# A change to a kernel

A Trainium2 kernel in raw Bass for eight cores. Each change is traced through the code before it is run; then its result is given, and at the end why.

## The inputs

From the reference program:

~~~python
kernel_name = 'mk_sandwich_d1_jaxref_1024_9bad88'
def setup_inputs(seed: int = 0):
    np.random.seed(seed)
    _w = jnp.asarray
    def _L0_attn_setup():
        import jax, jax.numpy as jnp
        import numpy as np
        B, S, D = (4, 2048, 1024)
        DK, DV = (1024, 1024)
        key = jax.random.key(seed)
        ks = jax.random.split(key, 5)
        x = jax.random.normal(ks[0], (B, S, D), dtype=jnp.float32)
        scale = 1.0 / np.sqrt(D)
        Wq = jax.random.normal(ks[1], (D, DK), dtype=jnp.float32) * scale
        Wk = jax.random.normal(ks[2], (D, DK), dtype=jnp.float32) * scale
        Wv = jax.random.normal(ks[3], (D, DV), dtype=jnp.float32) * scale
        Wo = jax.random.normal(ks[4], (DV, DV), dtype=jnp.float32) * (1.0 / np.sqrt(DV))
        return {'x': x, 'Wq': Wq, 'Wk': Wk, 'Wv': Wv, 'Wo': Wo}
    _L0_attn_in = _L0_attn_setup()
    def _L0_ffn_setup():
        import jax, jax.numpy as jnp
        import numpy as np
        GROUP = 16
        EPS = 1e-05
        def _dequant(q, scale):
            w = q.astype(jnp.float32) / 7.5 - 1.0
            return w * jnp.repeat(scale, GROUP, axis=1)
        def _qlora_linear(x, q, scale, bias, la, lb):
            w = _dequant(q, scale)
            base = jnp.einsum('btd,od->bto', x, w) + bias
            lora = jnp.einsum('btr,or->bto', jnp.einsum('btd,rd->btr', x, la), lb)
            return base + lora
        def _layernorm(x, g, b):
            mu = jnp.mean(x, axis=-1, keepdims=True)
            var = jnp.mean(jnp.square(x - mu), axis=-1, keepdims=True)
            return (x - mu) * jax.lax.rsqrt(var + EPS) * g + b
        key = jax.random.key(seed)
        ks = jax.random.split(key, 6)
        D, R, B, T = (1024, 32, 8, 4096)
        x = jax.random.normal(ks[0], (B, T, D), dtype=jnp.float32)
        qweights = jax.random.randint(ks[1], (6, D, D), 0, 16, dtype=jnp.int32)
        scales = jax.random.uniform(ks[2], (6, D, D // GROUP), dtype=jnp.float32)
        biases = jax.random.normal(ks[3], (6, D), dtype=jnp.float32) * 0.02
        lora_a = jax.random.normal(ks[4], (6, R, D), dtype=jnp.float32) * 0.02
        lora_b = jax.random.normal(ks[5], (6, D, R), dtype=jnp.float32) * 0.02
        ln_gamma = jnp.ones((3, D), dtype=jnp.float32)
        ln_beta = jnp.zeros((3, D), dtype=jnp.float32)
        return {'x': x, 'qweights': qweights, 'scales': scales, 'biases': biases, 'lora_a': lora_a, 'lora_b': lora_b, 'ln_gamma': ln_gamma, 'ln_beta': ln_beta}
    _L0_ffn_in = _L0_ffn_setup()
    _d = {
        "L0_attn_x": _L0_attn_in["x"],
        "L0_attn_Wq": _L0_attn_in["Wq"],
        "L0_attn_Wk": _L0_attn_in["Wk"],
        "L0_attn_Wv": _L0_attn_in["Wv"],
        "L0_attn_Wo": _L0_attn_in["Wo"],
        "L0_ffn_qweights": _L0_ffn_in["qweights"],
        "L0_ffn_scales": _L0_ffn_in["scales"],
        "L0_ffn_biases": _L0_ffn_in["biases"],
        "L0_ffn_lora_a": _L0_ffn_in["lora_a"],
        "L0_ffn_lora_b": _L0_ffn_in["lora_b"],
        "L0_ffn_ln_gamma": _L0_ffn_in["ln_gamma"],
        "L0_ffn_ln_beta": _L0_ffn_in["ln_beta"],
    }
    _x0 = _d["L0_attn_x"]
    _d["L0_attn_x"] = jax.random.normal(jax.random.fold_in(jax.random.key(seed), 1), (8, 4096, 1024), dtype=_x0.dtype)
    del _x0
    return _d
~~~

## The kernel

This version passes the check below. Parts that the changes do not touch are left out, as marked.

~~~python
import numpy as np
import ml_dtypes
import concourse.bass as bass
import concourse.mybir as mybir
from concourse.bass_utils import run_bass_kernel_spmd
from contextlib import ExitStack
F32 = mybir.dt.float32
BF16 = mybir.dt.bfloat16
I32 = mybir.dt.int32
AF = mybir.ActivationFunctionType
ALU = mybir.AluOpType
AX = mybir.AxisListType
D = 1024
NJ = 8
R = 32
NL = 6
EPS = 1e-5
NEG = -1.0e30
LNEXP = "natural_log_exp_and_others"
GELU = "gelu_and_others"
LE = 8
LT = 9
LV = 10
LA = 8
def build(S):
    NT = S // 128
    NG = S // 512
    NP = NG // 2
    nc = bass.Bass("TRN2", target_bir_lowering=False)
    x_h = nc.dram_tensor("x", [S, D], F32, kind="ExternalInput").ap()
    wqT_h = nc.dram_tensor("wqT", [D, D], F32, kind="ExternalInput").ap()
    wkT_h = nc.dram_tensor("wkT", [D, D], F32, kind="ExternalInput").ap()
    wvT_h = nc.dram_tensor("wvT", [D, D], F32, kind="ExternalInput").ap()
    wo_h = nc.dram_tensor("wo", [D, D], F32, kind="ExternalInput").ap()
    qwT_h = nc.dram_tensor("qwT", [NL, D, D], I32, kind="ExternalInput").ap()
    scT_h = nc.dram_tensor("scT", [NL, 64, D], F32, kind="ExternalInput").ap()
    la_h = nc.dram_tensor("la", [NL, R, D], F32, kind="ExternalInput").ap()
    lbT_h = nc.dram_tensor("lbT", [NL, R, D], F32, kind="ExternalInput").ap()
    brow_h = nc.dram_tensor("brow", [NL, 1, D], F32, kind="ExternalInput").ap()
    bcol_h = nc.dram_tensor("bcol", [128, NL * NJ], F32, kind="ExternalInput").ap()
    gcol_h = nc.dram_tensor("gcol", [128, 3 * NJ], F32, kind="ExternalInput").ap()
    tcol_h = nc.dram_tensor("tcol", [128, 3 * NJ], F32, kind="ExternalInput").ap()
    idb_h = nc.dram_tensor("idb", [128, 128], BF16, kind="ExternalInput").ap()
    mk_h = nc.dram_tensor("mk", [128, 128], BF16, kind="ExternalInput").ap()
    out_h = nc.dram_tensor("out", [S, D], F32, kind="ExternalOutput").ap()
    x2s = nc.dram_tensor("x2s", [S, D], F32, kind="Internal").ap()
    h0s = nc.dram_tensor("h0s", [NT, 128, D], BF16, kind="Internal").ap()
    wfs = nc.dram_tensor("wfs", [NL * NJ, 128, D], BF16, kind="Internal").ap()
# ... lines 49 to 57 left out
    NK = len(tile_of)
    NSTEP = NK + LV + 5
    ends_at = {final[n] + LV: n for n in range(NT)}
    def grp(n):
        return (NT - 1 - n) // 4
    def new_group(s):
        return s < NK and chunk_of[s] == 0 and (NT - 1 - tile_of[s]) % 4 == 3
    PS0 = final[3] + LV + 4
    prep_at = {PS0 + 2 * q: q for q in range(NL * NJ)}
    pq_wvo, pq_m, pq_qp, pq_qk, pq_lw = {}, {}, {}, {}, {}
    pt_xa, pt_p, pt_x2 = {}, {}, {}
    u = 0
    for m in range(3, NJ):
        for h in range(2):
# ... lines 72 to 75 left out
            pq_m[m, h] = u
            u += 1
    y = 0
    for tt in range(NT):
        pt_xa[tt] = y
        y += 1
    for s in range(NSTEP):
        if new_group(s):
            for m in range(NJ):
# ... lines 85 to 93 left out
            for h in range(2):
                pq_lw[prep_at[s], h] = u
                u += 1
        if s - 4 in ends_at:
            pt_x2[ends_at[s - 4]] = y
            y += 1
    NPQ, NPT = u, y
    def c1(g, b, e):
        return 8 * ((g * 3 + b) * 2 + e)
    def c2(g, b, e):
        return 8 * ((g * 2 + b) * 2 + e)
    def ring1(g, b, e, m):
        return 80 * g + 32 * b + 8 * e + m
    def ring2(g, b, e, m):
        return 80 * g + 32 * b + 16 + 8 * e + m
    def cf(g, e, t):
        return (g * 2 + e) * 4 + t
    def ln_ffn(g, b, e):
        return 3 * NT + 14 * g + 2 * b + e + 1
    def ln_before(g, b, e):
        if b == 0 and e == 0:
            return ln_ffn(g - 1, 2, 1)
        return ln_ffn(g, b, e) - 1
    OUTER = ExitStack()
    EO = OUTER.enter_context
    def sem(name):
        return EO(nc.semaphore(name))
    with OUTER:
        d_const, d_cols = sem("d_const"), sem("d_cols")
        d_x = [sem("d_x%d" % i) for i in range(4)]
        d_w = [sem("d_w%d" % i) for i in range(4)]
        d_b1 = sem("d_b1")
        d_xr = [sem("d_xr%d" % i) for i in range(3)]
        d_x2 = [sem("d_x2%d" % i) for i in range(3)]
        d_h0 = [sem("d_h0%d" % i) for i in range(2)]
        d_qw = [sem("d_qw%d" % i) for i in range(2)]
# ... lines 130 to 136 left out
        v_set, v_bn, v_sa, v_xn, v_pq, v_vp = (sem(n) for n in ("v_set", "v_bn", "v_sa", "v_xn", "v_pq", "v_vp"))
        v_b1, v_nm, v_er, v_s1, v_x2, v_s2, v_x2n = (sem(n) for n in (
            "v_b1", "v_nm", "v_er", "v_s1", "v_x2", "v_s2", "v_x2n"))
        v_wv, v_mw, v_ws = (sem(n) for n in ("v_wv", "v_mw", "v_ws"))
        v_sq, v_z, v_h, v_lo, v_mv, v_s3 = (sem(n) for n in ("v_sq", "v_z", "v_h", "v_lo", "v_mv", "v_s3"))
        a_wc, a_ln, a_rs, a_pt, a_vp, a_exp = (sem(n) for n in ("a_wc", "a_ln", "a_rs", "a_pt", "a_vp", "a_exp"))
# ... lines 143 to 145 left out
        p_pq, p_pt, p_vp, p_av = (sem(n) for n in ("p_pq", "p_pt", "p_vp", "p_av"))
        p_wv, p_l1, p_var, p_l2, p_f = (sem(n) for n in ("p_wv", "p_l1", "p_var", "p_l2", "p_f"))
        ident = EO(nc.sbuf_tensor("ident", [128, 128], BF16))
        maskn = EO(nc.sbuf_tensor("maskn", [128, 128], BF16))
        onesm = EO(nc.sbuf_tensor("onesm", [128, 128], BF16))
        bcol = EO(nc.sbuf_tensor("bcol_sb", [128, NL * NJ], F32))
        gcol = EO(nc.sbuf_tensor("gcol_sb", [128, 3 * NJ], F32))
        tcol = EO(nc.sbuf_tensor("tcol_sb", [128, 3 * NJ], F32))
        b1c = EO(nc.sbuf_tensor("b1c", [128, 3 * NJ], F32))
        bsum = EO(nc.sbuf_tensor("bsum", [128, 4], F32))
        epst = EO(nc.sbuf_tensor("epst", [128, 1], F32))
        zero = EO(nc.sbuf_tensor("zero", [128, 1], F32))
        bn = EO(nc.sbuf_tensor("bn", [128, 4 * 12], F32))
        mva = EO(nc.sbuf_tensor("mva", [128, 4 * 2], F32))
        mv1 = EO(nc.sbuf_tensor("mv1", [128, 4 * 2], F32))
        mv2 = EO(nc.sbuf_tensor("mv2", [128, 4 * 2], F32))
        lnc = EO(nc.sbuf_tensor("lnc", [128, 4], F32))
        rsa = EO(nc.sbuf_tensor("rsa", [128, 4], F32))
        rs1 = EO(nc.sbuf_tensor("rs1", [128, 4], F32))
        mr1 = EO(nc.sbuf_tensor("mr1", [128, 4], F32))
        rs2 = EO(nc.sbuf_tensor("rs2", [128, 4], F32))
        rt = EO(nc.sbuf_tensor("rt", [128, 4], F32))
        er = EO(nc.sbuf_tensor("er", [128, 4], F32))
        vv = EO(nc.sbuf_tensor("vv", [128, 4], F32))
        wsum = EO(nc.sbuf_tensor("wsum", [128, 4], F32))
        nmw = EO(nc.sbuf_tensor("nmw", [128, 2], F32))
        nmf = EO(nc.sbuf_tensor("nmf", [128, 4], F32))
        mx = EO(nc.sbuf_tensor("mx", [128, NT * NJ], F32))
        nmx = EO(nc.sbuf_tensor("nmx", [128, NT], F32))
        rsum = EO(nc.sbuf_tensor("rsum", [128, NT * NJ], F32))
        def views(*specs):
            made = []
            for group in specs[:-1]:
                with ExitStack() as tmp:
                    made += [tmp.enter_context(nc.sbuf_tensor(nm, [128, ne], ty)) for nm, ne, ty in group]
            return made + [EO(nc.sbuf_tensor(nm, [128, ne], ty)) for nm, ne, ty in specs[-1]]
        hTfA, RK0 = views([("hTfA", 4096, F32)], [("RK0", 8192, BF16)])
        RK = [RK0] + [EO(nc.sbuf_tensor("RK%d" % c, [128, 8192], BF16)) for c in range(1, NG - 1)]
# ... lines 184 to 194 left out
        wst, gTA, gTB, qT, pr, ptr, x2n = views(
            [("wst", 4096, F32)], [("gTA", 4096, BF16), ("gTB", 4096, BF16)],
            [("qT", 4096, BF16), ("pr", 2048, BF16), ("ptr", 1024, BF16), ("x2n", 1024, BF16)])
        loB, xtB, xr = views([("loB", 4096, BF16), ("xtB", 2048, F32)], [("xr", 4096, F32)])
        yB = xr
        xn, rsB, lnv, x2nT = views([("xn", 2048, BF16)], [("rsB", 512, F32), ("lnv", 512, F32)],
                                   [("x2nT", 2048, BF16)])
        b1row, lab = views([("b1row", 1024, F32)], [("lab", 2048, BF16)])
        qwt, wbf = (qwt0, qwt1), (wst0, wst1)
        W = [RK[NG - 2 - l] for l in range(NL)]
        WVT, WOB, WQT, WKT = RK[4], RK[5], RK[6], RK[7]
# ... lines 206 to 209 left out
        PQf = EO(nc.psum_tensor("PQf", [128, 1024], F32))
        AV0 = EO(nc.psum_tensor("AV0", [128, 1024], F32))
        AV1 = EO(nc.psum_tensor("AV1", [128, 1024], F32))
        with ExitStack() as tmp:
            PTf = tmp.enter_context(nc.psum_tensor("PTf", [128, 1024], F32))
        PT0 = EO(nc.psum_tensor("PT0", [128, 1024], BF16))
        PT1 = EO(nc.psum_tensor("PT1", [128, 1024], BF16))
        PT, AV, FP = (PT0, PT1), (AV0, AV1), (AV1, PTf, PQf)
        PQ = (PQf[:, 0:512], PQf[:, 512:1024])
        LIN = (PQ[0], PQ[1], AV0[:, 0:512])
        SIX = (PQ[0], PQ[1], AV0[:, 0:512], AV0[:, 512:1024], AV1[:, 0:512], AV1[:, 512:1024])
        VAR = AV0[:, 512:1024]
        def sl(t, i, n):
            return t[:, i * n:(i + 1) * n]
        def col(t, n):
            return t[:, n % 4:n % 4 + 1]
        def xnT(c, j):
            return RK[c][:, j * 512:(j + 1) * 512]
        def val(c, b, h):
            return RK[c][:, 4096 + b * 1024 + h * 512:4096 + b * 1024 + (h + 1) * 512]
        def wt(t, j, m):
            return t[:, j * 1024 + m * 128:j * 1024 + (m + 1) * 128]
        def hb(e, j):
            return hTb[e][:].rearrange("p (s j t) -> p j s t", s=4, j=NJ)[:, j]
        def t4(ap):
            return ap.rearrange("p (s t) -> p s t", s=4)
        with nc.Block() as block:
            @block.sync
            def _(q):
                q.dma_start(out=ident[:], in_=idb_h).then_inc(d_const, 16)
                q.dma_start(out=maskn[:], in_=mk_h).then_inc(d_const, 16)
                for k in range(32):
                    half, j = divmod(k // 2, NJ)
                    if k >= 4:
                        q.wait_ge(a_wc, k - 3)
                    q.dma_start(out=sl(wst, k % 4, 1024),
                                in_=wsrc[2 * half + k % 2][j * 128:(j + 1) * 128, :]).then_inc(d_w[k % 4], 16)
                    if k == 20:
                        q.dma_start(out=bcol[:], in_=bcol_h).then_inc(d_cols, 16)
                        q.dma_start(out=gcol[:], in_=gcol_h).then_inc(d_cols, 16)
                        q.dma_start(out=tcol[:], in_=tcol_h).then_inc(d_cols, 16)
                for b in range(3):
                    if b:
                        q.wait_ge(v_b1, b)
                    q.dma_start(out=b1row[:], in_=brow_h[2 * b].broadcast_to([128, 1024])).then_inc(d_b1, 16)
                def load_x(n):
                    i = NT - 1 - n
                    q.dma_start(out=sl(xr, n % 3, 1024),
                                in_=x_h[i * 128:(i + 1) * 128, :]).then_inc(d_xr[n % 3], 16)
                def store_h0(n):
                    q.wait_ge(a_pt, pt_x2[n] + 1)
                    q.dma_start(out=h0s[NT - 1 - n], in_=sl(x2nT, n % 2, 1024)).then_inc(d_h0[n % 2], 16)
                q.wait_ge(v_xn, NT)
                for n in range(3):
                    load_x(n)
                for n in range(NT):
                    i = NT - 1 - n
                    q.wait_ge(v_x2, n + 1)
                    q.dma_start(out=x2s[i * 128:(i + 1) * 128, :],
                                in_=sl(xr, n % 3, 1024)).then_inc(d_x2[n % 3], 16)
                    if n >= 1:
                        store_h0(n - 1)
                        if n + 2 < NT:
                            q.wait_ge(d_x2[(n - 1) % 3], 16 * ((n - 1) // 3 + 1))
                            q.wait_ge(v_x2n, n)
                            load_x(n + 2)
                    if n >= 8 and n % 4 == 0:
                        l = n // 4 - 2
                        q.wait_ge(p_av, final[n - 1] + 1)
                        for i2 in range(2):
                            q.wait_ge(d_ws[i2], 16 * 4 * (l + 1))
                        q.dma_start(out=W[l][:].rearrange("p (j o) -> p j o", j=NJ),
                                    in_=wfs[l * NJ:(l + 1) * NJ].rearrange("j p o -> p j o")).then_inc(d_wl[l], 16)
                store_h0(NT - 1)
                def load_h(g, e):
                    c = NG - 1 - 2 * g - e
                    if g == 0:
                        q.wait_ge(a_exp, NK)
                        q.wait_ge(p_pq, NPQ)
                    else:
                        q.wait_ge(p_f, cf(g - 1, e, 3) + 1)
                    for i2 in range(2):
                        q.wait_ge(d_h0[i2], 16 * (2 * (2 * g + e + 1)))
                    q.dma_start(out=hTb[e][:].rearrange("p (s f) -> p s f", s=4),
                                in_=h0s[4 * c:4 * c + 4].rearrange("s p f -> p s f")).then_inc(d_hb[e], 16)
                def load_x2(g, e, t):
                    row0 = (NG - 1 - 2 * g - e) * 512 + t * 128
                    if t < 2:
                        q.wait_ge(a_g, c1(g, 2, e) + 8)
                    else:
                        q.wait_ge(d_out[e][t % 2], 16 * (2 * g + 1))
                    q.dma_start(out=sl(xt[e], t % 2, 1024), in_=x2s[row0:row0 + 128, :]).then_inc(d_xt[e][t % 2], 16)
# ... lines 302 to 317 left out
            def _(g):
                def load_q(k):
                    l, j = divmod(k, NJ)
                    g.dma_start(out=qwt[k % 2][:], in_=qwT_h[l, j * 128:(j + 1) * 128, :]).then_inc(d_qw[k % 2], 16)
                def load_s(k, h):
                    l, j = divmod(k, NJ)
                    g.dma_start(out=sl(sct, h, 512), in_=scT_h[l, j * 8:(j + 1) * 8, h * 512:(h + 1) * 512]
                                .unsqueeze(1).broadcast_to([8, 16, 512])).then_inc(d_sc[h], 16)
                def store_w(k):
                    g.wait_ge(v_ws, k + 1)
                    g.dma_start(out=wfs[k], in_=wbf[k % 2][:]).then_inc(d_ws[k % 2], 16)
                def load_lab(l):
                    g.dma_start(out=lab[0:R, 0:1024], in_=la_h[l]).then_inc(d_lab, 16)
                    g.dma_start(out=lab[0:R, 1024:2048], in_=lbT_h[l]).then_inc(d_lab, 16)
                g.wait_ge(p_av, final[3] + 1)
                load_q(0)
                load_s(0, 0)
                load_s(0, 1)
                load_q(1)
                load_lab(0)
                for k in range(NL * NJ):
                    tw = qwt[k % 2][:].bitcast(F32)
                    g.wait_ge(d_qw[k % 2], 16 * (k // 2 + 1))
                    g.tensor_scalar(out=tw, in0=qwt[k % 2][:], scalar1=1.0 / 7.5, scalar2=-1.0, op0=ALU.mult,
                                    op1=ALU.add).then_inc(g_tw, 1)
                    g.wait_ge(g_tw, 3 * k + 1)
                    for h in range(2):
                        g.wait_ge(d_sc[h], 16 * (k + 1))
                        th = sl(tw, h, 512)
                        g.tensor_tensor(out=th, in0=th, in1=sl(sct, h, 512), op=ALU.mult).then_inc(g_tw, 1)
                        if k + 1 < NL * NJ:
                            g.wait_ge(g_tw, 3 * k + 2 + h)
                            load_s(k + 1, h)
                    if k:
                        store_w(k - 1)
                        if k + 1 < NL * NJ:
                            load_q(k + 1)
                    if k % NJ == NJ - 1 and k + 1 < NL * NJ:
                        g.wait_ge(p_pq, pq_lw[k, 1] + 1)
                        load_lab(k // NJ + 1)
                store_w(NL * NJ - 1)
                for gg in range(NP):
                    for e in range(2):
                        for t in range(4):
                            row0 = (NG - 1 - 2 * gg - e) * 512 + t * 128
                            f = cf(gg, e, t)
                            dst = sl(xt[e], t % 2, 1024)
                            g.wait_ge(a_fo, f + 1)
                            g.wait_ge(d_xt[e][t % 2], 16 * (2 * gg + t // 2 + 1))
                            g.tensor_tensor(out=dst, in0=sl(hTf[e], t, 1024), in1=dst, op=ALU.add).then_inc(g_o, 1)
                            g.wait_ge(g_o, f + 1)
                            g.dma_start(out=out_h[row0:row0 + 128, :], in_=dst).then_inc(d_out[e][t % 2], 16)
                for e in range(2):
                    for i in range(2):
                        g.wait_ge(d_out[e][i], 16 * 2 * NP)
            @block.tensor
            def _(t):
                def pq(u):
                    if u >= 2:
                        t.wait_ge(v_pq, u - 1)
                    return PQ[u % 2]
                def pt(y):
                    if y >= 2:
                        t.wait_ge(a_pt, y - 1)
                    return PT[y % 2]
                def product(a, b, places):
                    t.wait_ge(v_wv, 2)
                    for m in range(NJ):
                        for h in range(2):
                            if (m, h) not in places:
                                continue
                            bank = pq(places[m, h])
                            for j in range(NJ):
                                mm = t.matmul(bank, lhsT=wt(a, j, m),
                                              rhs=b[:, j * 1024 + h * 512:j * 1024 + (h + 1) * 512],
                                              start=(j == 0), stop=(j == NJ - 1))
                            mm.then_inc(p_pq, 1)
                t.wait_ge(d_const, 32)
                for j in range(NJ):
                    t.wait_ge(a_wc, 2 * j + 2)
                    for o in range(6):
# ... lines 399 to 401 left out
                        if j == NJ - 1:
                            mm.then_inc(p_wv, 1)
                for tt in range(NT + LA):
                    if tt == LA:
# ... lines 406 to 408 left out
                        product(WQT, WKT, pq_m)
                    if tt >= LA:
                        k = tt - LA
                        t.wait_ge(a_pt, pt_xa[k] + 1)
                        t.wait_ge(v_pq, pq_wvo[NJ - 1, 1] + 1)
                        for h in range(2):
                            if k >= 2:
# ... lines 416 to 418 left out
                            for j in range(NJ):
                                mm = t.matmul(AV[k % 2][:, h * 512:(h + 1) * 512],
                                              lhsT=RK[k // 4][:, j * 512 + (k % 4) * 128:j * 512 + (k % 4 + 1) * 128],
                                              rhs=wvo[:, j * 1024 + h * 512:j * 1024 + (h + 1) * 512],
                                              start=(j == 0), stop=(j == NJ - 1))
                            mm.then_inc(p_vp, 1)
                    if 1 <= tt <= NT:
                        k = tt - 1
                        bank = pt(pt_xa[k])
                        t.wait_ge(v_xn, k + 1)
                        for j in range(NJ):
                            mm = t.transpose(sl(bank, j, 128), xn[:, (k % 2) * 1024 + j * 128:(k % 2) * 1024 + (j + 1) * 128],
                                             ident[:])
                        mm.then_inc(p_pt, 1)
                t.wait_ge(v_vp, NT)
                t.wait_ge(a_vp, NT)
                for s in range(NSTEP):
                    if new_group(s):
                        c = grp(tile_of[s])
                        t.wait_ge(v_pq, pq_m[NJ - 1, 1] + 1)
                        for m in range(NJ):
                            bank = pq(pq_qp[c, m])
                            for j in range(NJ):
                                mm = t.matmul(bank, lhsT=wt(MM, j, m), rhs=xnT(c, j),
                                              start=(j == 0), stop=(j == NJ - 1))
                            mm.then_inc(p_pq, 1)
                    if s < NK:
                        n, c, w = tile_of[s], chunk_of[s], width[s]
# ... lines 447 to 449 left out
                        for m in range(NJ):
# ... lines 451 to 454 left out
                            if m == 0 and c == i // 4:
                                t.matmul(bank[:, (w - 1) * 128:w * 128], lhsT=ident[:], rhs=maskn[:],
                                         start=False, stop=False)
                        mm.then_inc(p_pq, 1)
                    if 0 <= s - LT < NK:
                        k = s - LT
                        bank = pt(pt_p[k])
                        t.wait_ge(a_exp, k + 1)
                        for b in range(width[k]):
                            mm = t.transpose(sl(bank, b, 128), pr[:, (k % 4) * 512 + b * 128:(k % 4) * 512 + (b + 1) * 128],
                                             ident[:])
                        mm.then_inc(p_pt, 1)
                    if 0 <= s - LV < NK:
                        k = s - LV
                        n, c, w = tile_of[k], chunk_of[k], width[k]
                        t.wait_ge(a_pt, pt_p[k] + 1)
                        if c == 0 and n >= 2:
                            t.wait_ge(a_lnb, n - 1)
                        for b in range(w):
                            for h in range(2):
                                mm = t.matmul(AV[n % 2][:, h * 512:(h + 1) * 512],
                                              lhsT=ptr[:, (k % 2) * 512 + b * 128:(k % 2) * 512 + (b + 1) * 128],
                                              rhs=val(c, b, h), start=(c == 0 and b == 0),
                                              stop=(k == final[n] and b == w - 1))
                        mm.then_inc(p_av, 1)
                    if s in prep_at:
                        k = prep_at[s]
# ... lines 482 to 484 left out
                            t.matmul(bank, lhsT=lab[0:R, (k % NJ) * 128:(k % NJ + 1) * 128],
                                     rhs=lab[0:R, 1024 + h * 512:1024 + (h + 1) * 512],
                                     start=True, stop=True).then_inc(p_pq, 1)
                    if s - 4 in ends_at:
                        n = ends_at[s - 4]
                        bank = pt(pt_x2[n])
                        t.wait_ge(v_x2n, n + 1)
                        for j in range(NJ):
                            mm = t.transpose(sl(bank, j, 128), sl(x2n, j, 128), ident[:])
                        mm.then_inc(p_pt, 1)
                def free1(u):
                    if u < 3:
                        t.wait_ge(v_pq, NPQ)
                        t.wait_ge(a_lnb, NT)
                        return
                    gg, r0 = divmod(u - 3, 80)
                    b, r0 = divmod(r0, 32)
                    second, r0 = divmod(r0, 16)
                    e, m = divmod(r0, 8)
                    if second:
                        t.wait_ge(v_h, c2(gg, b, e) + m + 1)
                    else:
                        t.wait_ge(a_y, c1(gg, b, e) + m + 1)
                def variance(g, b, e, m):
                    k = c1(g, b, e)
                    t.wait_ge(v_sq, k + m + 1)
                    if m == 0 and k:
                        t.wait_ge(a_ln, ln_before(g, b, e))
                    mm = t.matmul(VAR, lhsT=onesm[:], rhs=sl(gT[e], m, 512), start=(m == 0), stop=(m == NJ - 1))
                    if m == NJ - 1:
                        mm.then_inc(p_var, 1)
                def lin1(g, b, e, before):
                    wl = W[2 * b]
# ... lines 518 to 522 left out
                    for m in range(NJ):
                        u = ring1(g, b, e, m)
                        free1(u)
                        for j in range(NJ):
                            if b and m == 0:
                                t.wait_ge(a_hb, c2(g, b - 1, e) + j + 1)
                            mm = t.matmul(LIN[u % 3], lhsT=wt(wl, j, m), rhs=hb(e, j),
                                          start=(j == 0), stop=(j == NJ - 1))
                        mm.then_inc(p_l1, 1)
                        if m < 2 and before is not None:
                            variance(*before, 6 + m)
# ... lines 534 to 549 left out
                def last(g, e, before):
                    t.wait_ge(d_wl[5], 16)
                    for ss in range(4):
# ... lines 553 to 560 left out
                        for h in range(2):
# ... lines 562 to 570 left out
                            for o in range(4 * h, 4 * h + 4):
# ... lines 572 to 576 left out
                                mm = t.matmul(dst, lhsT=loS[e][:, o * 512 + ss * 128:o * 512 + (ss + 1) * 128],
                                              rhs=ident[:], start=False, stop=(o == 4 * h + 3))
                        mm.then_inc(p_f, 1)
                for g in range(NP):
                    for b in range(3):
# ... lines 582 to 590 left out
            def _(v):
                n_bn = 0
                def stats(k, src0, src1, mv):
                    nonlocal n_bn
                    b0 = (k % 4) * 12
                    v.bn_stats(out=bn[:, b0:b0 + 6], in_=src0).then_inc(v_bn, 1)
                    v.bn_stats(out=bn[:, b0 + 6:b0 + 12], in_=src1).then_inc(v_bn, 1)
                    n_bn += 2
                    v.wait_ge(v_bn, n_bn)
                    return v.bn_aggr(out=mv[:, (k % 4) * 2:(k % 4) * 2 + 2], in_=bn[:, b0:b0 + 12])
# ... lines 601 to 603 left out
                def xnorm(tt):
                    v.wait_ge(a_rs, tt + 1)
                    if tt >= 2:
                        v.wait_ge(p_pt, pt_xa[tt - 2] + 1)
                    k = tt % 4
                    v.tensor_scalar(out=sl(xn, tt % 2, 1024), in0=sl(xr, k, 1024), scalar1=mva[:, 2 * k:2 * k + 1],
                                    scalar2=col(rsa, tt), op0=ALU.subtract, op1=ALU.mult).then_inc(v_xn, 1)
                for o in range(6):
                    v.wait_ge(p_wv, o + 1)
                    v.tensor_copy(out=wvo[:, o * 512:(o + 1) * 512], in_=SIX[o]).then_inc(v_wv, 1)
                for tt in range(NT + LA):
# ... lines 615 to 640 left out
                    if tt >= NT and tt - NT < 3:
                        b = tt - NT
                        v.wait_ge(d_b1, 16 * (b + 1))
                        v.tensor_reduce(out=bsum[:, b:b + 1], in_=b1row[:], axis=AX.X, op=ALU.add,
                                        negate=True).then_inc(v_b1, 1)
                v.wait_ge(d_cols, 48)
                v.wait_ge(v_b1, 3)
                for b in range(3):
                    v.scalar_tensor_tensor(out=sl(b1c, b, NJ), in0=bsum[:, b:b + 1].broadcast_to([128, NJ]),
                                           scalar=1.0 / 1024.0, in1=sl(bcol, 2 * b, NJ), op0=ALU.mult,
                                           op1=ALU.add).then_inc(v_b1, 1)
                for s in range(NSTEP):
                    if new_group(s):
# ... lines 654 to 697 left out
                    if s - 3 in ends_at:
                        n = ends_at[s - 3]
                        k = n % 4
                        v.wait_ge(a_rs2, n + 1)
                        if n >= 1:
                            v.wait_ge(p_pt, pt_x2[n - 1] + 1)
                        v.tensor_scalar(out=x2n[:], in0=sl(xr, n % 3, 1024), scalar1=mv2[:, 2 * k:2 * k + 1],
                                        scalar2=col(rs2, n), op0=ALU.subtract, op1=ALU.mult).then_inc(v_x2n, 1)
                    if s in prep_at:
                        k = prep_at[s]
# ... lines 708 to 712 left out
                        for h in range(2):
# ... lines 714 to 721 left out
                            else:
                                mm = v.scalar_tensor_tensor(out=wbf[k % 2][:, h * 512:(h + 1) * 512], in0=th,
                                                            scalar=1.0, in1=PQ[u % 2],
                                                            op0=ALU.mult, op1=ALU.add)
                                mm.then_inc(v_pq, 1)
                        if l % 2 == 0:
                            kc = 8 * (l // 2) + k % NJ
# ... lines 729 to 738 left out
                def square(g, b, e, m):
                    v.wait_ge(a_y, c1(g, b, e) + m + 1)
                    if m == 0:
# ... lines 742 to 745 left out
                        else:
                            v.wait_ge(a_pt, NPT)
                            v.wait_ge(p_av, NK)
                            v.wait_ge(p_pt, NPT)
                    ya = sl(yS[e], m, 512)
                    v.tensor_tensor(out=sl(gT[e], m, 512), in0=ya, in1=ya, op=ALU.mult).then_inc(v_sq, 1)
                def scaled(g, b, e, j):
                    ya = sl(yS[e], j, 512)
                    v.wait_ge(a_rstd, c1(g, b, e) // 8 + 1)
                    v.tensor_tensor(out=ya, in0=ya, in1=rstd[e][:], op=ALU.mult).then_inc(v_z, 1)
                def update(g, b, e, m):
                    u = ring2(g, b, e, m)
                    v.wait_ge(p_l2, c2(g, b, e) + m + 1)
                    dst = t4(sl(hTf[e], m, 512))
                    if b == 0 and m == 0 and g:
                        v.wait_ge(g_o, cf(g - 1, e, 3) + 1)
                    v.scalar_tensor_tensor(out=dst, in0=t4(LIN[u % 3]), scalar=bcol[:, (2 * b + 1) * NJ + m:(2 * b + 1) * NJ + m + 1],
                                           in1=(hb(e, m) if b == 0 else dst), op0=ALU.add, op1=ALU.add).then_inc(v_h, 1)
                def rest(g, e, j):
                    v.wait_ge(a_g, c1(g, 2, e) + j // 2 + 1)
                    v.wait_ge(a_hb, c2(g, 1, e) + j + 1)
                    v.scalar_tensor_tensor(out=t4(sl(loS[e], j, 512)), in0=t4(sl(hTf[e], j, 512)),
                                           scalar=bcol[:, 5 * NJ + j:5 * NJ + j + 1], in1=hb(e, j),
                                           op0=ALU.add, op1=ALU.subtract).then_inc(v_lo, 1)
                def row_stats(g, e, ss):
                    f = cf(g, e, ss)
                    k = f % 4
                    bank = FP[f % 3]
                    v.wait_ge(p_f, f + 1)
                    if f >= 4:
                        v.wait_ge(a_fo, f - 3)
                    stats(f, bank[:, 0:512], bank[:, 512:1024], mv2).then_inc(v_mv, 1)
                    v.wait_ge(v_mv, f + 1)
                    v.tensor_scalar(out=col(nmf, f), in0=mv2[:, 2 * k:2 * k + 1], scalar1=-1.0, scalar2=None,
                                    op0=ALU.mult).then_inc(v_s3, 1)
                share = (0, 0, 1, 2, 1, 2, 1, 1)
                def scale_some(g, b, e, m):
                    j0 = sum(share[:m])
                    for j in range(j0, j0 + share[m]):
                        scaled(g, b, e, j)
# ... lines 786 to 810 left out
            def _(a):
                n_ln = 0
                def rstd_of(var, bias, dst):
                    nonlocal n_ln
                    lc = lnc[:, n_ln % 2:n_ln % 2 + 1]
                    n_ln += 1
                    a.activation(out=lc, in_=var, func=AF.Ln, bias=bias, scale=1.0).then_inc(a_ln, 1)
                    a.wait_ge(a_ln, n_ln)
                    return a.activation(out=dst, in_=lc, func=AF.Exp, bias=zero[:], scale=-0.5)
                def load_x(tt):
                    k = tt % 4
                    a.dma_start(out=sl(xr, k, 1024), in_=x_h[tt * 128:(tt + 1) * 128, :]).then_inc(d_x[k], 16)
                def cast(k):
                    half, j = divmod(k // 2, NJ)
                    a.wait_ge(d_w[k % 4], 16 * (k // 4 + 1))
                    a.copy(out=sl(wdst[2 * half + k % 2], j, 1024), in_=sl(wst, k % 4, 1024)).then_inc(a_wc, 1)
                a.preload_act_table_set(LNEXP)
                for k in range(12):
# ... lines 829 to 834 left out
                for tt in range(NT + LA):
# ... lines 836 to 842 left out
                    if tt >= LA:
                        k = tt - LA
                        a.wait_ge(p_vp, 2 * k + 1)
                        a.copy(out=val(k // 4, k % 4, 0), in_=AV[k % 2][:, 0:512]).then_inc(a_vp, 1)
                    if 1 <= tt <= NT:
                        k = tt - 1
                        y = pt_xa[k]
                        a.wait_ge(p_pt, y + 1)
                        a.copy(out=RK[k // 4][:, 0:4096].rearrange("p (j t) -> p j t", j=NJ)[:, :, (k % 4) * 128:(k % 4 + 1) * 128],
                               in_=PT[y % 2][:].rearrange("p (j t) -> p j t", j=NJ)).then_inc(a_pt, 1)
                        if k + 4 < NT:
                            a.wait_ge(v_xn, k + 1)
                            load_x(k + 4)
                for s in range(NSTEP):
                    if 0 <= s - LE < NK:
                        k = s - LE
                        n, c, w = tile_of[k], chunk_of[k], width[k]
                        a.wait_ge(v_nm, n + 1)
                        if k >= 4:
                            a.wait_ge(p_pt, pt_p[k - 4] + 1)
                        a.activation(out=pr[:, (k % 4) * 512:(k % 4) * 512 + w * 128],
                                     in_=SR[:, (k % 9) * 512:(k % 9) * 512 + w * 128], func=AF.Exp,
                                     bias=nmx[:, n:n + 1], scale=1.0,
                                     accum_out=rsum[:, n * NJ + c:n * NJ + c + 1]).then_inc(a_exp, 1)
                    if 0 <= s - LT < NK:
                        k = s - LT
                        y = pt_p[k]
                        w = width[k]
                        a.wait_ge(p_pt, y + 1)
                        if k >= 2:
                            a.wait_ge(p_av, k - 1)
                        a.copy(out=ptr[:, (k % 2) * 512:(k % 2) * 512 + w * 128],
                               in_=PT[y % 2][:, 0:w * 128]).then_inc(a_pt, 1)
                    if s - 1 in ends_at:
                        n = ends_at[s - 1]
# ... lines 878 to 888 left out
                        k = n % 4
                        a.wait_ge(v_s2, n + 1)
                        rstd_of(mv2[:, 2 * k + 1:2 * k + 2], epst[:], col(rs2, n)).then_inc(a_rs2, 1)
                    if s - 4 in ends_at:
                        n = ends_at[s - 4]
                        y = pt_x2[n]
                        a.wait_ge(p_pt, y + 1)
                        if n >= 2:
                            a.wait_ge(d_h0[n % 2], 16 * (n // 2))
                        a.copy(out=sl(x2nT, n % 2, 1024), in_=PT[y % 2][:]).then_inc(a_pt, 1)
                def take(g, b, e, m):
                    u = ring1(g, b, e, m)
                    a.wait_ge(p_l1, c1(g, b, e) + m + 1)
                    if b == 0 and m == 0:
                        if g:
                            a.wait_ge(p_f, cf(g - 1, e, 3) + 1)
                            for i in range(2):
                                a.wait_ge(d_out[e][i], 16 * 2 * g)
                        elif e == 0:
                            a.wait_ge(v_b1, 6)
                            a.wait_ge(p_pq, NPQ)
                        else:
                            a.wait_ge(v_x2n, NT)
                            for i in range(3):
                                a.wait_ge(d_x2[i], 16 * ((NT - 1 - i) // 3 + 1))
                    a.activation(out=sl(yS[e], m, 512), in_=LIN[u % 3], func=AF.Identity,
                                 bias=b1c[:, b * NJ + m:b * NJ + m + 1], scale=1.0).then_inc(a_y, 1)
                def deviation(g, b, e):
                    nonlocal n_ln
                    k = c1(g, b, e) // 8
                    if k == 0:
                        for i in range(2):
                            a.wait_ge(d_h0[i], 16 * (NT // 2))
                    a.preload_act_table_set(LNEXP)
                    a.wait_ge(p_var, k + 1)
# ... lines 924 to 928 left out
                def gelu(g, b, e, j):
                    a.wait_ge(v_z, c1(g, b, e) + j + 1)
                    a.activation(out=sl(gT[e], j, 512), in_=sl(yS[e], j, 512), func=AF.Gelu,
                                 scale=gcol[:, b * NJ + j:b * NJ + j + 1],
                                 bias=tcol[:, b * NJ + j:b * NJ + j + 1]).then_inc(a_g, 1)
                def round_h(g, b, e, m):
                    a.wait_ge(v_h, c2(g, b, e) + m + 1)
                    a.copy(out=hb(e, m), in_=t4(sl(hTf[e], m, 512))).then_inc(a_hb, 1)
                def row_out(g, e, ss):
                    f = cf(g, e, ss)
                    k = f % 4
                    a.wait_ge(v_s3, f + 1)
                    rstd_of(mv2[:, 2 * k + 1:2 * k + 2], epst[:], col(rs1, f)).then_inc(a_rs1, 1)
                    a.wait_ge(a_rs1, NT + 2 * f + 1)
                    a.activation(out=col(mr1, f), in_=col(nmf, f), func=AF.Copy, scale=col(rs1, f)).then_inc(a_rs1, 1)
                    a.wait_ge(a_rs1, NT + 2 * f + 2)
                    a.wait_ge(v_lo, 8 * (2 * g + e) + 8)
                    a.activation(out=sl(hTf[e], ss, 1024), in_=FP[f % 3][:], func=AF.Identity,
                                 scale=col(rs1, f), bias=col(mr1, f)).then_inc(a_fo, 1)
                share = (0, 0, 1, 2, 1, 2, 1, 1)
                def gelu_some(g, b, e, m):
                    j0 = sum(share[:m])
                    for j in range(j0, j0 + share[m]):
                        gelu(g, b, e, j)
# ... lines 953 to 978 left out
def _cols(v):
    k = v.shape[0]
    return np.ascontiguousarray(v.reshape(k, 8, 128).transpose(2, 0, 1).reshape(128, k * 8), np.float32)
# ... lines 982 to 1009 left out
~~~

## The check

Each version is built for the chip and then run in the instruction-level simulator with its race detector on. The run must end, and the outputs must be finite and agree with the reference within bounds. A version can fail by a data race, a semaphore race, a deadlock, NaN or inf, wrong values, a read of memory that it has not written, or a refusal by the build. The simulator fills memory that was never written with NaN and refuses most reads of bytes that still belong to an earlier tile.

## Change 1, to the kernel above

~~~diff
--- before.py
+++ after.py
@@ -65,7 +65,7 @@
     PS0 = final[3] + LV + 4
     prep_at = {PS0 + 2 * q: q for q in range(NL * NJ)}
     pq_wvo, pq_m, pq_qp, pq_qk, pq_lw = {}, {}, {}, {}, {}
-    pt_xa, pt_p, pt_x2 = {}, {}, {}
+    pt_p = {}
     u = 0
     for m in range(3, NJ):
         for h in range(2):
@@ -76,9 +76,6 @@
             pq_m[m, h] = u
             u += 1
     y = 0
-    for tt in range(NT):
-        pt_xa[tt] = y
-        y += 1
     for s in range(NSTEP):
         if new_group(s):
             for m in range(NJ):
@@ -94,9 +91,6 @@
             for h in range(2):
                 pq_lw[prep_at[s], h] = u
                 u += 1
-        if s - 4 in ends_at:
-            pt_x2[ends_at[s - 4]] = y
-            y += 1
     NPQ, NPT = u, y
     def c1(g, b, e):
         return 8 * ((g * 3 + b) * 2 + e)
@@ -123,6 +117,8 @@
         d_x = [sem("d_x%d" % i) for i in range(4)]
         d_w = [sem("d_w%d" % i) for i in range(4)]
         d_b1 = sem("d_b1")
+        d_ta = [sem("d_ta%d" % i) for i in range(2)]
+        d_tb = [sem("d_tb%d" % i) for i in range(2)]
         d_xr = [sem("d_xr%d" % i) for i in range(3)]
         d_x2 = [sem("d_x2%d" % i) for i in range(3)]
         d_h0 = [sem("d_h0%d" % i) for i in range(2)]
@@ -238,7 +234,16 @@
             def _(q):
                 q.dma_start(out=ident[:], in_=idb_h).then_inc(d_const, 16)
                 q.dma_start(out=maskn[:], in_=mk_h).then_inc(d_const, 16)
+                def turn_x(tt):
+                    q.wait_ge(v_xn, tt + 1)
+                    if tt >= 2:
+                        q.wait_ge(d_ta[tt % 2], 16 * (tt // 2))
+                    q.dma_start_transpose(
+                        out=RK[tt // 4][:, 0:4096].rearrange("p (j t) -> p j t", j=NJ)[:, :, (tt % 4) * 128:(tt % 4 + 1) * 128],
+                        in_=sl(xn, tt % 2, 1024)).then_inc(d_ta[tt % 2], 16)
                 for k in range(32):
+                    if k >= 20 and k % 2 == 0:
+                        turn_x((k - 20) // 2)
                     half, j = divmod(k // 2, NJ)
                     if k >= 4:
                         q.wait_ge(a_wc, k - 3)
@@ -256,10 +261,17 @@
                     i = NT - 1 - n
                     q.dma_start(out=sl(xr, n % 3, 1024),
                                 in_=x_h[i * 128:(i + 1) * 128, :]).then_inc(d_xr[n % 3], 16)
+                def turn_h(n):
+                    q.wait_ge(v_x2n, n + 1)
+                    if n >= 2:
+                        q.wait_ge(d_h0[n % 2], 16 * (n // 2))
+                    q.dma_start_transpose(out=sl(x2nT, n % 2, 1024).rearrange("p (j t) -> p j t", j=NJ),
+                                          in_=x2n[:]).then_inc(d_tb[n % 2], 16)
                 def store_h0(n):
-                    q.wait_ge(a_pt, pt_x2[n] + 1)
+                    q.wait_ge(d_tb[n % 2], 16 * (n // 2 + 1))
                     q.dma_start(out=h0s[NT - 1 - n], in_=sl(x2nT, n % 2, 1024)).then_inc(d_h0[n % 2], 16)
-                q.wait_ge(v_xn, NT)
+                for tt in range(6, NT):
+                    turn_x(tt)
                 for n in range(3):
                     load_x(n)
                 for n in range(NT):
@@ -268,11 +280,12 @@
                     q.dma_start(out=x2s[i * 128:(i + 1) * 128, :],
                                 in_=sl(xr, n % 3, 1024)).then_inc(d_x2[n % 3], 16)
                     if n >= 1:
-                        store_h0(n - 1)
+                        turn_h(n - 1)
                         if n + 2 < NT:
                             q.wait_ge(d_x2[(n - 1) % 3], 16 * ((n - 1) // 3 + 1))
-                            q.wait_ge(v_x2n, n)
                             load_x(n + 2)
+                    if n >= 2:
+                        store_h0(n - 2)
                     if n >= 8 and n % 4 == 0:
                         l = n // 4 - 2
                         q.wait_ge(p_av, final[n - 1] + 1)
@@ -280,6 +293,8 @@
                             q.wait_ge(d_ws[i2], 16 * 4 * (l + 1))
                         q.dma_start(out=W[l][:].rearrange("p (j o) -> p j o", j=NJ),
                                     in_=wfs[l * NJ:(l + 1) * NJ].rearrange("j p o -> p j o")).then_inc(d_wl[l], 16)
+                turn_h(NT - 1)
+                store_h0(NT - 2)
                 store_h0(NT - 1)
                 def load_h(g, e):
                     c = NG - 1 - 2 * g - e
@@ -409,7 +424,7 @@
                         product(WQT, WKT, pq_m)
                     if tt >= LA:
                         k = tt - LA
-                        t.wait_ge(a_pt, pt_xa[k] + 1)
+                        t.wait_ge(d_ta[k % 2], 16 * (k // 2 + 1))
                         t.wait_ge(v_pq, pq_wvo[NJ - 1, 1] + 1)
                         for h in range(2):
                             if k >= 2:
@@ -422,14 +437,6 @@
                                               rhs=wvo[:, j * 1024 + h * 512:j * 1024 + (h + 1) * 512],
                                               start=(j == 0), stop=(j == NJ - 1))
                             mm.then_inc(p_vp, 1)
-                    if 1 <= tt <= NT:
-                        k = tt - 1
-                        bank = pt(pt_xa[k])
-                        t.wait_ge(v_xn, k + 1)
-                        for j in range(NJ):
-                            mm = t.transpose(sl(bank, j, 128), xn[:, (k % 2) * 1024 + j * 128:(k % 2) * 1024 + (j + 1) * 128],
-                                             ident[:])
-                        mm.then_inc(p_pt, 1)
                 t.wait_ge(v_vp, NT)
                 t.wait_ge(a_vp, NT)
                 for s in range(NSTEP):
@@ -485,13 +492,6 @@
                             t.matmul(bank, lhsT=lab[0:R, (k % NJ) * 128:(k % NJ + 1) * 128],
                                      rhs=lab[0:R, 1024 + h * 512:1024 + (h + 1) * 512],
                                      start=True, stop=True).then_inc(p_pq, 1)
-                    if s - 4 in ends_at:
-                        n = ends_at[s - 4]
-                        bank = pt(pt_x2[n])
-                        t.wait_ge(v_x2n, n + 1)
-                        for j in range(NJ):
-                            mm = t.transpose(sl(bank, j, 128), sl(x2n, j, 128), ident[:])
-                        mm.then_inc(p_pt, 1)
                 def free1(u):
                     if u < 3:
                         t.wait_ge(v_pq, NPQ)
@@ -604,7 +604,7 @@
                 def xnorm(tt):
                     v.wait_ge(a_rs, tt + 1)
                     if tt >= 2:
-                        v.wait_ge(p_pt, pt_xa[tt - 2] + 1)
+                        v.wait_ge(d_ta[tt % 2], 16 * (tt // 2))
                     k = tt % 4
                     v.tensor_scalar(out=sl(xn, tt % 2, 1024), in0=sl(xr, k, 1024), scalar1=mva[:, 2 * k:2 * k + 1],
                                     scalar2=col(rsa, tt), op0=ALU.subtract, op1=ALU.mult).then_inc(v_xn, 1)
@@ -700,7 +700,7 @@
                         k = n % 4
                         v.wait_ge(a_rs2, n + 1)
                         if n >= 1:
-                            v.wait_ge(p_pt, pt_x2[n - 1] + 1)
+                            v.wait_ge(d_tb[(n - 1) % 2], 16 * ((n - 1) // 2 + 1))
                         v.tensor_scalar(out=x2n[:], in0=sl(xr, n % 3, 1024), scalar1=mv2[:, 2 * k:2 * k + 1],
                                         scalar2=col(rs2, n), op0=ALU.subtract, op1=ALU.mult).then_inc(v_x2n, 1)
                     if s in prep_at:
@@ -844,15 +844,9 @@
                         k = tt - LA
                         a.wait_ge(p_vp, 2 * k + 1)
                         a.copy(out=val(k // 4, k % 4, 0), in_=AV[k % 2][:, 0:512]).then_inc(a_vp, 1)
-                    if 1 <= tt <= NT:
-                        k = tt - 1
-                        y = pt_xa[k]
-                        a.wait_ge(p_pt, y + 1)
-                        a.copy(out=RK[k // 4][:, 0:4096].rearrange("p (j t) -> p j t", j=NJ)[:, :, (k % 4) * 128:(k % 4 + 1) * 128],
-                               in_=PT[y % 2][:].rearrange("p (j t) -> p j t", j=NJ)).then_inc(a_pt, 1)
-                        if k + 4 < NT:
-                            a.wait_ge(v_xn, k + 1)
-                            load_x(k + 4)
+                    if 4 <= tt < NT:
+                        a.wait_ge(v_xn, tt - 3)
+                        load_x(tt)
                 for s in range(NSTEP):
                     if 0 <= s - LE < NK:
                         k = s - LE
@@ -889,13 +883,6 @@
                         k = n % 4
                         a.wait_ge(v_s2, n + 1)
                         rstd_of(mv2[:, 2 * k + 1:2 * k + 2], epst[:], col(rs2, n)).then_inc(a_rs2, 1)
-                    if s - 4 in ends_at:
-                        n = ends_at[s - 4]
-                        y = pt_x2[n]
-                        a.wait_ge(p_pt, y + 1)
-                        if n >= 2:
-                            a.wait_ge(d_h0[n % 2], 16 * (n // 2))
-                        a.copy(out=sl(x2nT, n % 2, 1024), in_=PT[y % 2][:]).then_inc(a_pt, 1)
                 def take(g, b, e, m):
                     u = ring1(g, b, e, m)
                     a.wait_ge(p_l1, c1(g, b, e) + m + 1)
~~~

### Trace

1. The diff, hunk by hunk.
 - Index tables: `pt_xa` and `pt_x2` go, so `y`, `NPT` and the PT0/PT1 ring count only `pt_p`.
 - Semaphores: `d_ta[2]` and `d_tb[2]` are new.
 - Sync: `turn_x` (DMA transpose, xn slot to RK) sits in the weight loop from k=20, and for tt 6..31 after it.
 - Sync: `turn_h` (x2n to x2nT); `store_h0` waits on `d_tb` and trails by one more tile; the waits `v_xn, NT` and `v_x2n, n` go.
 - Tensor: both transpose blocks go; the V product waits on `d_ta`.
 - Vector: `xnorm` waits on `d_ta`, the x2n write on `d_tb`.
 - Scalar: both PT copies go; `load_x(k + 4)` at iteration k+1 becomes `load_x(tt)` at iteration tt.

2. PT ring. With S=4096, NT=32, NG=8, NP=4. `pt(y)` waits `a_pt, y - 1`, and both `p_pt` and `a_pt` now rise once per `pt_p` entry. For y=2 the wait is 1, the copy of y=0. `square` still waits `a_pt, NPT` and `p_pt, NPT` with the smaller NPT. The counts agree.

3. Legality of the transposes. They are bf16, issued from the SP queue, with SBUF destination, 128 partitions and offsets in multiples of 256 bytes. The Trainium skill's DMA page asks for a 2-byte dtype, HWDGE, a partition count that is a multiple of 16, and 32-byte alignment. All hold. The output `[128, 8, 128]` receives block j of the row transposed, matching `xnT(c, j)` with its 512-element pitch. Only SP transposes, so the two-stream corruption rule is not met.

4. Are `d_ta` and `d_tb` ever shared by two DMAs in flight? `turn_x(2)` waits `d_ta[0] >= 16`, so tile 0 has landed. `turn_x(31)` waits `d_ta[1] >= 240`, tiles 1..29. `turn_h(2)` waits `d_h0[0] >= 16`, and that store followed `d_tb[0] >= 16`. One DMA at a time per semaphore.

5. xn reuse. `xnorm(2)` waits `d_ta[0] >= 16`: slot 0 was read by `turn_x(0)`. The last, `xnorm(31)`, waits `d_ta[1] >= 240`, which is tile 29. Closed.

6. x2nT occupies the bytes of xn. Can `turn_h(0)` overwrite xn while `turn_x(30)` still reads it? The tensor engine waits `d_ta[k % 2], 16 * (k // 2 + 1)` for all 32 tiles before any attention step, and `v_x2n` lies behind that. Ordered.

7. RK[4] holds WVT until the weight products are done. The removed ACT copy was ordered after them through `p_pt`. Does `turn_x(16)` keep an order? It waits `v_xn >= 17`, hence `a_rs >= 17`. By then ACT has loaded tile 16 at iteration 16, after `a.wait_ge(p_vp, 1)` at iteration 8, and the tensor engine raises `p_vp` only after the product that reads WVT and WOB. The new order is indirect but present; the same holds for RK[5], and for RK[6..7] through ACT's later `p_vp` waits, which lie behind the product of WQT and WKT.

8. x2n and its stores. The x2n write n waits for `turn_h(n-1)`: at n=1 `d_tb[0] >= 16`, at n=31 `d_tb[0] >= 256`. Sync issues `turn_h(n-1)` at iteration n after `v_x2 >= n+1`, which V signals before x2n n. `store_h0(n-2)` is issued at iteration n and `turn_h(n)`, at iteration n+1, waits for it. No cycle there. `load_x(n + 2)` loses `v_x2n, n`, but `turn_h(n-1)` makes that same wait just before it.

9. Sync also stops at n=8, 12, ... for `d_ws`. Could V sit at x2n(9), needing `turn_h(8)`, before prep 7 is reached? Prep 7 is at final[3]+LV+18, while tile 9 ends 40 steps after tile 3 (four tiles of 7 chunks, two of 6). For n=28, prep 47 is at +98 against tile 29 at +110. Prep comes first.

10. x2n shares the wst bytes with gTB. Before `square(0, 0, 1, m)` writes there, sync has passed `store_h0(31)`, which waits `d_tb[1] >= 256`, and only then issues `load_h`, on whose data lin1 depends. Closed by sync's program order. The xr bytes: `load_x(0)` on sync now follows `turn_x(31)`, which waits `v_xn >= 32`. Closed.

11. Weight loop. `turn_x(0)` precedes load k=20 and needs `v_xn >= 1`, hence `p_wv` = 6, `a_wc >= 16` (loads 0..15) and the first `a_rs`. The exact cast order is left out. The first 16 casts must precede the first rstd, leaving 16 for the tt loop, and load 20 would be needed about two iterations in. No contradiction shows.

12. The x loads on the scalar queue. The xr has four slots there, so tiles 0..3 are loaded in advance. Before: iteration 1 ended with `load_x(4)`, iteration 2 with `load_x(5)`, three tiles ahead. After: `if 4 <= tt < NT: a.wait_ge(v_xn, tt - 3); load_x(tt)`, so `load_x(4)` is issued at the end of iteration 4. The slot wait is right: tile 0 normalised, `v_xn >= 1`.

13. What does ACT do earlier in iteration 4? The rstd that raises `a_rs` must stand in the left-out lines at the head of that loop, since the rest of the body is printed. It needs the statistics of its tile, and those need `d_x`. If it treats tile tt at iteration tt (the natural range, as the PE and ACT blocks for tile tt-1 ran one iteration later), then at iteration 4 ACT waits for the statistics of tile 4, V waits `d_x[0] >= 32`, and the only DMA that raises it stands behind ACT's own wait. If the rstd trails by one tile, `load_x(4)` at iteration 4 serves iteration 5 and all is well. The printed lines do not fix the index.

14. If the cycle is there it bites on every schedule: ACT stops at tile 4, V at its statistics, sync at `turn_x(4)`, and PE without `d_ta`.

15. Weighing. Buffer reuse, semaphore counts and transpose rules all close. The weak place is the shift of `load_x` from three tiles ahead to none, behind an rstd in the same iteration of an in-order queue. The old pipeline's one-iteration skew points to rstd(tt) at iteration tt. The forecast is a deadlock at the fifth x tile, with real doubt because that line is left out; failing that, a pass, whose riskiest access is `turn_x(16)` into RK[4], closed by `p_vp`.

Verdict before the run: it deadlocks (chance of passing: 45 in 100).

### Result

The version deadlocked.

~~~text
DeadlockException: Deadlock detected!
simulate(): machine quiescent with 5 timeline(s) still parked — deadlock:
  Core 0: DVE waits for ACT, ACT waits for DVE.
  Core 0: DVE is stuck at I-11591 (EventSemaphore, just before kernel.py:596): d_x0 (Sem102) is 16 and must be >= 32. ACT I-15276 (DMACopy, kernel.py:822) would add 16, but comes 9 instructions after I-15267, where ACT is stuck; 6 more instructions would add to it.
  Core 0: ACT is stuck at I-15267 (EventSemaphore, just before kernel.py:817): v_sa (Sem148) is 4 and must be >= 5. DVE I-11595 (BNStatsAggregate, kernel.py:600) would add 1, but comes 4 instructions after I-11591, where DVE is stuck; 27 more instructions would add to it.
  Core 0: PL is stuck at I-617 (EventSemaphore, just before kernel.py:336): p_av (Sem187) is 0 and must be >= 32. PE I-2607 (Matmult, kernel.py:482) would add 1, but comes 1062 instructions after I-1545, where PE is stuck; 143 more instructions would add to it.
  Core 0: SP is stuck at I-106 (EventSemaphore, just before kernel.py:241): v_xn (Sem149) is 3 and must be >= 4. DVE I-11598 (TensorScalarPtr, kernel.py:609) would add 1, but comes 7 instructions after I-11591, where DVE is stuck; 28 more instructions would add to it.
  Core 0: PE is stuck at I-1545 (EventSemaphore, just before kernel.py:406): v_pq (Sem150) is 0 and must be >= 1. DVE I-11632 (TensorCopy, kernel.py:627) would add 1, but comes 41 instructions after I-11591, where DVE is stuck; 329 more instructions would add to it.
~~~

## Trying a fix

Steps 12 to 14 found it: ACT awaits `v_sa` 5, DVE `d_x0` 32. A repair must issue `load_x(tt + 3)` at iteration `tt`. A second ring: `turn_x(6)` follows `q.wait_ge(v_b1, b)`, which needs DVE iteration 32, while `xnorm(8)` needs `turn_x(6)`; it must move ahead.

~~~diff
--- before.py
+++ after.py
@@ -255,4 +255,7 @@
                         q.dma_start(out=tcol[:], in_=tcol_h).then_inc(d_cols, 16)
                 for b in range(3):
+                    if b == 1:
+                        for tt in range(6, NT):
+                            turn_x(tt)
                     if b:
                         q.wait_ge(v_b1, b)
@@ -271,6 +274,4 @@
                     q.wait_ge(d_tb[n % 2], 16 * (n // 2 + 1))
                     q.dma_start(out=h0s[NT - 1 - n], in_=sl(x2nT, n % 2, 1024)).then_inc(d_h0[n % 2], 16)
-                for tt in range(6, NT):
-                    turn_x(tt)
                 for n in range(3):
                     load_x(n)
@@ -845,7 +846,7 @@
                         a.wait_ge(p_vp, 2 * k + 1)
                         a.copy(out=val(k // 4, k % 4, 0), in_=AV[k % 2][:, 0:512]).then_inc(a_vp, 1)
-                    if 4 <= tt < NT:
-                        a.wait_ge(v_xn, tt - 3)
-                        load_x(tt)
+                    if 1 <= tt < NT - 3:
+                        a.wait_ge(v_xn, tt)
+                        load_x(tt + 3)
                 for s in range(NSTEP):
                     if 0 <= s - LE < NK:
~~~

Tile 4 is loaded at ACT iteration 1 once tile 0 is normalised, restoring the old lead. `turn_x(6)` to `turn_x(31)` now precede the first `v_b1` wait; the first `b1row` load stays ahead of them. Weight loads likely keep pace with two casts per iteration. The remaining risk is a fault that the stop at tile 4 hid, in the values or buffer order of the DMA transposes. A pass is more likely than not. Chance of passing: 68 in 100.

The patched version passed the check.

The run confirms that both patched queue orders together deadlock no more and that the transposed values agree; it was not run on a chip. The patch cures the fault and keeps every DMA transpose. It takes back only the later place of the x loads on the scalar queue, and it moves `turn_x(6)` to `turn_x(31)` forward on sync. The sentence "A repair must issue `load_x(tt + 3)` at iteration `tt`" is too strict: by the code, `load_x(tt + 1)` at iteration `tt` would also stand ahead of ACT's wait for that tile's statistics (not run). The `turn_x` hunk was not tested alone: the second ring was never seen in a run, and the place of `xnorm(8)` before DVE iteration 32 rests on left-out lines, as does the forecast's two casts per iteration.

## Why change 1 failed

An in-order queue may not wait for work that needs an increment standing behind that wait. The rule comes from the code and the message. Before the change, `load_x(k + 4)` with k = tt - 1 sent tile 4 out at iteration 1, ahead of the rstd that needs it.

The same rule likely condemns `turn_x(6)` behind sync's `v_b1` wait (not run alone). Before the change, no work that `xnorm` needs stood behind that wait.

A chip would hang too, since the Trainium skill names unsatisfiable semaphore waits as a cause of hangs.

The trace in hindsight. The forecast was right. Steps 12 and 13 decided it; step 13 guessed the rstd index from left-out lines, and the message settles that guess.

Step 14 is false in two places: "sync at `turn_x(4)`" should be `turn_x(3)` (`v_xn` 3, needs 4), and "PE without `d_ta`" should be PE at `v_pq` 0, needs 1.

Step 15 is likely false in "failing that, a pass": sync's `v_b1` wait before `turn_x(6)` would likely have stopped that version too (not run). Step 13's "all is well", for an rstd that trails by one tile, is too strong for the same reason. No step traced that wait; in the patched version `turn_x(6)` to `turn_x(31)` stand ahead of it.

To carry over. When a load moves to a later iteration of an in-order queue, check that no earlier wait on that queue needs its data. When new work goes onto a queue, also trace every wait already standing in front of it.
